# A change to a kernel

A Trainium2 kernel in raw Bass. Each change is traced through the code before it is run; then its result is given, and at the end why.

## The inputs

From the reference program:

~~~python
kernel_name = 'mk_conv_attn_hybrid_d2_conv_nchw128_r4_519542'
~~~

The reference program's inputs, by name, type and shape:

~~~text
x: float32 [8, 32, 16, 16]
L0_conv_offset_w: float32 [18, 32, 3, 3]
L0_conv_offset_b: float32 [18]
L0_conv_weight: float32 [32, 32, 3, 3]
L0_conv_bias: float32 [32]
L1_attn_W_in: float32 [32, 128]
L1_attn_W_delta: float32 [64, 64]
L1_attn_W_B: float32 [64, 64]
L1_attn_W_C: float32 [64, 64]
L1_attn_W_out: float32 [64, 32]
L1_attn_A: float32 [64, 64]
L1_attn_D: float32 [64]
L1_ffn_ffn_w1: float32 [33, 19, 32, 128]
L1_ffn_ffn_b1: float32 [33, 19, 128]
L1_ffn_ffn_w2: float32 [33, 19, 128, 32]
L1_ffn_ffn_b2: float32 [33, 19, 32]
L1_ffn_wq: float32 [33, 19, 32, 32]
L1_ffn_wk: float32 [33, 19, 32, 32]
L1_ffn_wv: float32 [33, 19, 32, 32]
L1_ffn_wo: float32 [33, 19, 32, 32]
L1_ffn_attn_mask: bool [33, 19]
L1_ffn_ffn_mask: bool [33, 19]
~~~

## The kernel

This version passes the check below. Parts that the changes do not touch are left out, as marked.

~~~python
from contextlib import ExitStack
import concourse.bass as bass
from concourse import mybir
B, C, HW = 8, 32, 256
SIDE = 16
PAIRS, HALVES = 4, 2
TAPS = 9
OFFS = 2 * TAPS
DI = 64
LAYERS, OPS, HID = 33, 19, 128
TOK = HALVES * HW
SEQ = PAIRS * HW
GN_EPS = 1e-5
BANK = 512
GROUPS, PER = 4, 16
def columns(sizes):
    at, out = 0, {}
    for name, size in sizes:
        out[name] = (at, at + size)
        at += size
    return out, at
CONST, CONST_W = columns([("offset_b", 1), ("conv_b", 1), ("level", SIDE), ("ident", 128),
                          ("centre", 128), ("pairs", PAIRS), ("onehot", HALVES * (2 * PER - 1)), ("grid", TOK)])
SSM, SSM_W = columns([("w_xs", PAIRS * DI), ("w_delta", 128), ("w_b", 128), ("w_c", 128),
                      ("w_gate", PAIRS * HALVES * 128), ("w_out", HALVES * C), ("a", DI)])
def hybrid_kernel(nc, x, const, offset_w, conv_w, ssm_w, spread_w, masks, steps, w_attn, w_up, w_down, out):
    f32, bf16, i32, u32, u8 = (mybir.dt.float32, mybir.dt.bfloat16, mybir.dt.int32, mybir.dt.uint32, mybir.dt.uint8)
    ALU = mybir.AluOpType
    ACT = mybir.ActivationFunctionType
    AX = mybir.AxisListType
    SCALE = 1.0 / C ** 0.5
    ctx = ExitStack()
    with ctx:
        def sb(name, shape, dt=f32):
            return ctx.enter_context(nc.sbuf_tensor(name, shape, dt))
        def sem(name):
            return ctx.enter_context(nc.semaphore(name))
# ... lines 38 to 51 left out
        t2 = sb("t2", [128, TOK])
# ... lines 53 to 59 left out
        fin = sb("fin", [128, TOK])
# ... lines 61 to 69 left out
        def region(phase, n):
            a = used[phase]
            used[phase] = a + n
            assert used[phase] <= 31 * 1024
            return pool[:, a:a + n]
        PADDED = SIDE + 2
        HATS = 8 * 6 * SIDE
# ... lines 77 to 95 left out
        wat = region("ffn", 128)
        wup = region("ffn", HID + 4)[:, 0:HID + 1]
        wdn = region("ffn", C + 4)[:, 0:C + 1]
# ... lines 99 to 105 left out
        hid = region("ffn", PAIRS * TOK).rearrange("p (q n) -> p q n", q=PAIRS)
# ... lines 107 to 111 left out
        tab = sb("tab", [1, OPS * 3 * LAYERS])
        cand = sb("cand", [1, 3 * LAYERS])
        best = sb("best", [1, 4])
        cur = sb("cur", [1, 1])
        ctl = sb("ctl", [1, 4], i32)
        first_hid = sb("first_hid", [128, 1])
        ps = ctx.enter_context(nc.psum_tensor("ps", [128, 8 * BANK], f32))
        def bank(i, n=1):
            return ps[:, i * BANK:(i + n) * BANK]
        SLOTS = 3
        def on_pool(e):
            return e % GROUPS == GROUPS - 1 and e < DI - 1
        def on_dve_upto(e):
            return sum(not on_pool(i) for i in range(e + 1))
        def slot(e):
            return bank(2 + 2 * ((e + 2) % SLOTS), 2)
# ... lines 128 to 153 left out
        eps_set = sem("eps_set")
        late_scanned, late_prod_ready = sem("late_scanned"), sem("late_prod_ready")
        h_ready, row_done, ctl_step, ctl_words, ctl_ready, ctl_read, held = map(
            sem, ["h_ready", "row_done", "ctl_step", "ctl_words", "ctl_ready", "ctl_read", "held"])
        w_attn_in, w_up_in, w_down_in = sem("w_attn_in"), sem("w_up_in"), sem("w_down_in")
        bd_ready, qkv_done, qv_ready, k_ready, score_done, max_ready, exp_done, probT_done, probT_ready = map(
            sem, ["bd_ready", "qkv_done", "qv_ready", "k_ready", "score_done", "max_ready", "exp_done", "probT_done",
                  "probT_ready"])
        pv_done, ri_wide_ready, ri_turn_done, ri_turned_ready, head_ready, attn_out, attn_step = map(
            sem, ["pv_done", "ri_wide_ready", "ri_turn_done", "ri_turned_ready", "head_ready", "attn_out", "attn_step"])
        relu_table, exp_table = sem("relu_table"), sem("exp_table")
        up_done, act_relu, down_done, step_over = map(sem, ["up_done", "act_relu", "down_done", "step_over"])
        first_up_done, first_relu = sem("first_up_done"), sem("first_relu")
        fin_ready = [sem(f"fin_ready{half}") for half in range(HALVES)]
        out_stored = sem("out_stored")
        block = ctx.enter_context(nc.Block())
        ROWS = 3
        def sampling_chunk(eng, it, j):
            eng.wait_ge(hat_ready, it + 1)
            if it:
                eng.wait_ge(samp_turned, 6 * (it - 1) + 2 * j + 2)
            now = hat[:, it, :, 2 * j:2 * j + 2, :]
            eng.tensor_tensor(samp[j].rearrange("p c (y x) -> p c y x", y=SIDE),
                              now[:, :, 0, :].unsqueeze(3).broadcast_to([128, 8, SIDE, SIDE]),
                              now[:, :, 1, :].unsqueeze(2).broadcast_to([128, 8, SIDE, SIDE]),
                              ALU.mult).then_inc(samp_made[j], 1)
        def column_half(c):
            return slice(c * BANK, (c + 1) * BANK)
        def turn_bank(q):
            return 4 if q == PAIRS - 1 else 2
        def hold(eng, semaphore, value):
            eng.wait_ge(semaphore, value)
            eng.sem_inc(held, 1)
        def load_control(eng, regs):
            eng.load(regs, ctl[0:1, 0:4])
            eng.sem_inc(ctl_read, 1)
        def store(eng, half):
            eng.dma_start(out[half], fin[:, half * HW:(half + 1) * HW]).then_inc(out_stored, 16)
        def control_registers(eng, tag):
            return [eng.alloc_register(f"{tag}_{n}") for n in ("layer", "op", "attn", "ffn")]
        def counters(eng, tag):
            regs = [eng.alloc_register(f"{tag}_{n}") for n in ("steps", "attns", "ffns")]
            for r in regs:
                eng.reg_mov(r, 0)
            return regs
        @block.sync
        def _(sp):
            for half in range(HALVES):
                sp.dma_start(xq[:, half * HW:(half + 1) * HW], x[half]).then_inc(x_in, 16)
            sp.dma_start(offw[:, :], offset_w).then_inc(offw_in, 16)
            sp.dma_start(cst[:, :], const).then_inc(const_in, 16)
            sp.dma_start(convw[:, :], conv_w).then_inc(convw_in, 16)
            sp.dma_start(ssmw[:, :], ssm_w).then_inc(ssmw_in, 16)
            sp.dma_start(spread[:, :], spread_w).then_inc(spread_in, 16)
            sp.dma_start(mask8[:, :], masks).then_inc(ctl_in, 16)
            sp.dma_start(stepno[:, :], steps).then_inc(ctl_in, 16)
            for p, groups in ((0, (0, 1)), (1, (0, 1)), (2, (0, 1)), (0, (2,)), (1, (2,)), (2, (2,)),
                              (0, (3,)), (1, (3,)), (2, (3,))):
                sp.wait_ge(part_ready[p], 2)
                for g in groups:
                    sp.dma_start(stack[32 * p:32 * p + 32, g * SEQ:(g + 1) * SEQ],
                                 pieces[p][32 * g:32 * g + 32, :]).then_inc(stack_in[g], 16)
            regs = control_registers(sp, "sp")
            steps_done, _, _ = counters(sp, "sp")
            layer, op = regs[0], regs[1]
            sp.wait_ge(ctl_ready, 1)
            load_control(sp, regs)
            with sp.While(lambda: sp.snap(layer) < LAYERS):
                with sp.If(sp.snap(steps_done) > 0):
                    hold(sp, step_over, sp.snap(steps_done))
                sp.reg_add(steps_done, steps_done, 1)
                at = sp.snap(sp.snap(layer) * OPS + sp.snap(op), min_val=0, max_val=LAYERS * OPS - 1)
                sp.dma_start(wup, w_up[bass.ds(at, 1), :, :].rearrange("o c n -> (o c) n").unsqueeze(0)
                             .broadcast_to([PAIRS, C, HID + 1])).then_inc(w_up_in, 16)
                sp.dma_start(wdn, w_down[bass.ds(at, 1), :, :].rearrange("o c n -> (o c) n")).then_inc(w_down_in, 16)
                hold(sp, w_up_in, sp.snap(steps_done) * 16)
                hold(sp, w_down_in, sp.snap(steps_done) * 16)
                hold(sp, ctl_ready, sp.snap(steps_done) + 1)
                load_control(sp, regs)
            sp.wait_ge(fin_ready[0], 1)
            store(sp, 0)
            sp.wait_ge(out_stored, 16 * HALVES)
        @block.gpsimd
        def _(pool_e):
            pool_e.memset(ones[:, :], 1.0).then_inc(table_input, 1)
            pool_e.memset(eps[:, :], GN_EPS).then_inc(eps_set, 1)
            pool_e.memset(zero_bf[:, :], 0.0).then_inc(zero_set, 1)
            pool_e.memset(xpad, 0.0).then_inc(pad_zeroed, 1)
            pool_e.memset(wbd[:, :, :], 0.0).then_inc(wbd_zeroed, 1)
            pool_e.wait_ge(spread_in, 16)
            pool_e.tensor_copy(picks[:, :].rearrange("p (j b d) -> p b j d", j=PER, b=HALVES),
                               spread[:, :].rearrange("p (b j) -> p b j", b=HALVES).unsqueeze(3)
                               .broadcast_to([96, HALVES, PER, DI])).then_inc(picks_ready, 1)
            pool_e.wait_ge(const_in, 16)
            onehot = part["onehot"].rearrange("p (b w) -> p b w", b=HALVES)
            pool_e.tensor_copy(chosen[:, 0:2 * PER - 1], onehot[:, 0, :]).then_inc(chosen_ready, 1)
            pool_e.tensor_copy(chosen[:, 2 * PER - 1:], onehot[:, 1, PER - 1:]).then_inc(chosen_ready, 1)
            pool_e.tensor_copy(row0_picks[:, :].rearrange("p (k d) -> p k d", k=GROUPS * HALVES),
                               ident.rearrange("p (k j) -> p k j", j=PER)[:, :, 0].unsqueeze(2)
                               .broadcast_to([128, GROUPS * HALVES, DI])).then_inc(row0_picks_ready, 1)
            for it in range(HALVES * ROWS):
                sampling_chunk(pool_e, it, 2)
            pool_e.wait_ge(c_ready, 1)
            def product(e):
                j, g = divmod(e, GROUPS)
                if j >= 2:
                    pool_e.wait_ge(prod_summed, j - 1)
                pool_e.wait_ge(scanned, e + 1)
                return prod[GROUPS * (j % 2) + g], state[e % GROUPS]
            def added(j):
                e = GROUPS * j + GROUPS - 1
                pool_e.wait_ge(delta_copied, j + 1)
                if j:
                    pool_e.wait_ge(scanned, e - GROUPS + 1)
                pool_e.tensor_tensor(dbx[e % GROUPS], bx, delta_wide[j % 2], ALU.mult).then_inc(pool_dbx_ready, 1)
            pool_e.wait_ge(bx_ready, 1)
            for e in range(DI - 2):
                j, g = divmod(e, GROUPS)
                to, of = product(e)
                pool_e.tensor_tensor(to, of, cn, ALU.mult).then_inc(prod_ready, 1)
                if g == 0 and j < PER - 1:
                    added(j)
            to, of = product(DI - 2)
            for c in range(2):
                pool_e.tensor_tensor(to[:, column_half(c)], of[:, column_half(c)], cn[:, column_half(c)],
                                     ALU.mult).then_inc(late_prod_ready, 1)
        @block.scalar
        def _(act):
            def bring_in(function, n):
                act.activation(unused[:, 0:1], ones[:, :], function).then_inc(act_step, 1)
                act.wait_ge(act_step, n)
# ... lines 285 to 287 left out
            act.wait_ge(gn_var, 2)
            act.activation(gsd[:, :], mv[:, :, 1], ACT.Sqrt, bias=eps[:, :]).then_inc(gn_sd, 1)
            def evacuate_filters(n):
                half, side = divmod(n, 2)
                for two in range(2):
                    act.wait_ge(z_done, 2 * n + two + 1)
                    act.activation(zs[:, half, 2 * two:2 * two + 2, side, :], bank(3 + 2 * two, 2)
                                   .rearrange("p (q k) -> p q k", q=2)[:, :, 0:TAPS * C], ACT.Copy).then_inc(z_ready, 1)
            def hats(i):
                act.wait_ge(hat_abs, i + 1)
                v = hat[:, i, :, :, :].rearrange("p c o y -> p (c o y)")
                act.activation(v, v, ACT.Relu, bias=1.0, scale=-1.0).then_inc(hat_ready, 1)
            evacuate_filters(0)
            evacuate_filters(1)
# ... lines 302 to 316 left out
            def layer_norm(n):
                act.wait_ge(ln_cen, n + 1)
                act.activation(sq[:, :], bank(1), ACT.Square).then_inc(ln_sq, 1)
                act.wait_ge(ln_var, n + 1)
                act.activation(root[:, :], bank(2)[:, 0:16], ACT.Sqrt, bias=eps[:, :]).then_inc(ln_sd, 1)
            layer_norm(0)
            act.wait_ge(xs_done, 1)
# ... lines 324 to 334 left out
            def copy_delta(e):
                j = e // GROUPS
                act.wait_ge(delta_spread, e + 1)
                if j >= 2:
                    act.wait_ge(pool_dbx_ready, j - 1)
                act.activation(delta_wide[j % 2], slot(e), ACT.Copy).then_inc(delta_copied, 1)
            for e in range(DI):
# ... lines 342 to 345 left out
                if on_pool(e):
                    act.wait_ge(delta_copied, j + 1)
                else:
                    act.wait_ge(dbx_ready, on_dve_upto(e))
                act.activation(decay[:, :, 1:HW], decay[:, :, 1:HW], ACT.Exp,
                               scale=wt["a"][:, PER * g + j:PER * g + j + 1]).then_inc(da_ready, 1)
                act.activation(decay[:, :, 0], zero_bf[:, 0:PAIRS], ACT.Copy).then_inc(da_ready, 1)
            act.wait_ge(gate_in_done, 1)
            act.activation(gate, slot(DI - 3), ACT.Silu).then_inc(gate_ready, 1)
            bring_in(ACT.Sqrt, 3)
            layer_norm(1)
            regs = control_registers(act, "act")
            steps_done, attns, ffns = counters(act, "act")
            act.wait_ge(ctl_ready, 1)
            load_control(act, regs)
            with act.While(lambda: act.snap(regs[0]) < LAYERS):
                act.reg_add(steps_done, steps_done, 1)
                with act.If(act.snap(regs[2]) > 0):
                    a = act.snap(attns)
                    at = act.snap(act.snap(regs[0]) * OPS + act.snap(regs[1]), min_val=0, max_val=LAYERS * OPS - 1)
                    act.dma_start(wat, w_attn[bass.ds(at, 1), :, :].rearrange("o c n -> (o c) n").unsqueeze(0)
                                  .broadcast_to([PAIRS, C, 128])).then_inc(w_attn_in, 16)
                    act.activation(unused[:, 1:2], ones[:, :], ACT.Exp).then_inc(exp_table, 1)
                    act.wait_ge(exp_table, a + 1)
                    act.wait_ge(qkv_done, 3 * a + 1)
                    act.activation(qs, bank(0), ACT.Copy).then_inc(qv_ready, 1)
                    act.wait_ge(qkv_done, 3 * a + 3)
                    act.activation(vs, bank(2), ACT.Copy).then_inc(qv_ready, 1)
                    for q in range(PAIRS):
                        act.wait_ge(max_ready, PAIRS * a + q + 1)
                        if q >= 2:
                            act.wait_ge(probT_done, PAIRS * a + q - 1)
                        for c in range(4):
                            i = 4 * q + c
                            act.activation(es[q % 2][:, c, :], bank(4 + 2 * (q % 2), 2)[:, c * HW:(c + 1) * HW],
                                           ACT.Exp, bias=nm[:, i:i + 1], scale=SCALE,
                                           accum_out=sm[:, i:i + 1]).then_inc(exp_done, 1)
                    act.wait_ge(ri_turn_done, a + 1)
                    act.activation(ri_turned, bank(1), ACT.Copy).then_inc(ri_turned_ready, 1)
                    act.reg_add(attns, attns, 1)
                with act.If(act.snap(regs[3]) > 0):
                    f = act.snap(ffns)
                    act.activation(unused[:, 2:3], ones[:, :], ACT.Relu).then_inc(relu_table, 1)
                    act.wait_ge(relu_table, f + 1)
                    act.wait_ge(w_down_in, act.snap(steps_done) * 16)
                    for q in range(PAIRS):
                        act.wait_ge(up_done, PAIRS * f + q + 1)
                        act.activation(hid[:, q, :], bank(4 + q), ACT.Relu, bias=wdn[:, C:C + 1]).then_inc(act_relu, 1)
                    act.wait_ge(down_done, f + 1)
                    act.activation(h[:, :], bank(0), ACT.Identity, bias=wup[:, HID:HID + 1]).then_inc(h_ready, 1)
                    act.reg_add(ffns, ffns, 1)
                hold(act, h_ready, 1 + act.snap(attns) + act.snap(ffns))
                act.sem_inc(step_over, 1)
                hold(act, ctl_ready, act.snap(steps_done) + 1)
                load_control(act, regs)
            act.wait_ge(fin_ready[1], 1)
            store(act, 1)
        @block.vector
        def _(dve):
            made = [0]
            def step(ins):
                ins.then_inc(dve_step, 1)
                made[0] += 1
            def settle():
                dve.wait_ge(dve_step, made[0])
            dve.wait_ge(x_in, 16 * HALVES)
            for half in range(HALVES):
                step(dve.bn_stats(stats[:, half, :], xq[:, half * HW:(half + 1) * HW]))
# ... lines 414 to 430 left out
            dve.wait_ge(const_in, 16)
            dve.scalar_tensor_tensor(off, bank(2), part["offset_b"], part["grid"], ALU.add, ALU.add)\
               .then_inc(off_ready, 1)
            def distances(i):
                kk, half = divmod(i, HALVES)
                pos = bank(1)[:, half * HW:(half + 1) * HW].rearrange("p (c o) -> p c o", c=8)[:, :, 6 * kk:6 * kk + 6]
                v = hat[:, i, :, :, :]
                dve.tensor_tensor(v, pos.unsqueeze(3).broadcast_to([128, 8, 6, SIDE]),
                                  part["level"].unsqueeze(1).unsqueeze(1).broadcast_to([128, 8, 6, SIDE]),
                                  ALU.subtract).then_inc(hat_diff, 1)
                dve.wait_ge(hat_diff, i + 1)
                flat = v.rearrange("p c o y -> p (c o y)")
                dve.scalar_tensor_tensor(flat, flat, -1.0, flat, ALU.mult, ALU.max).then_inc(hat_abs, 1)
            dve.wait_ge(offT_done, 1)
            for half in range(HALVES):
# ... lines 446 to 451 left out
            dve.wait_ge(conv_done, 1)
            dve.tensor_scalar(t1[:, :], bank(0), part["conv_b"], None, ALU.add).then_inc(ln_in, 1)
            def layer_norm(n, dst):
                dve.wait_ge(ln_sq, n + 1)
                step(dve.tensor_copy(cen[:, :], bank(1)))
                dve.wait_ge(ln_sd, n + 1)
                step(dve.reciprocal(inv[:, :], root[:, :]))
                settle()
                dve.tensor_copy(inv_wide[:, :].rearrange("p (k c) -> p k c", k=16),
                                inv[:, :].unsqueeze(2).broadcast_to([128, 16, C])).then_inc(ln_inv, 1)
                dve.wait_ge(ln_turned, n + 1)
                return dve.tensor_tensor(dst[:, :], cen[:, :], bank(2), ALU.mult)
# ... lines 464 to 486 left out
            def added(e):
                dve.wait_ge(delta_spread, e + 1)
                if e >= GROUPS:
                    dve.wait_ge(scanned, e - GROUPS + 1)
                dve.tensor_tensor(dbx[e % GROUPS], bx, slot(e), ALU.mult).then_inc(dbx_ready, 1)
            def scan(e):
                if on_pool(e):
                    dve.wait_ge(pool_dbx_ready, e // GROUPS + 1)
                else:
                    dve.wait_ge(dbx_ready, on_dve_upto(e))
                dve.wait_ge(da_ready, 2 * e + 2)
                if e >= GROUPS:
                    dve.wait_ge(prod_ready, e - GROUPS + 1)
                dve.tensor_tensor_scan(state[e % GROUPS], slot(e), dbx[e % GROUPS], 0.0, ALU.mult, ALU.add)\
                   .then_inc(scanned, 1)
            added(0)
# ... lines 503 to 509 left out
            for c in range(2):
                dve.tensor_tensor_scan(state[-1][:, column_half(c)], slot(DI - 1)[:, column_half(c)],
                                       dbx[-1][:, column_half(c)], 0.0, ALU.mult, ALU.add).then_inc(late_scanned, 1)
                dve.wait_ge(late_scanned, c + 1)
                dve.wait_ge(prod_summed, PER - 2)
# ... lines 515 to 522 left out
            for half in range(HALVES):
                ins = dve.tensor_tensor(t2[:, half * HW:(half + 1) * HW], t1[:, half * HW:(half + 1) * HW],
                                        bank(2)[:, half * HW:(half + 1) * HW], ALU.add)
                if half:
                    ins.then_inc(ln_in, 1)
                else:
                    step(ins)
            settle()
            layer_norm(1, h).then_inc(h_ready, 1)
            regs = control_registers(dve, "dve")
            steps_done, attns, ffns = counters(dve, "dve")
            op_reg = dve.alloc_register("dve_chosen")
            def next_step(n):
                hold(dve, row_done, n + 1)
                c = 6 * n
                row = bank(3)[0:1, 0:OPS]
                dve.max(top[:, :], row).then_inc(ctl_step, 1)
                hold(dve, ctl_step, c + 1)
                dve.max_index(idx[:, :], top[:, :], row).then_inc(ctl_step, 1)
                hold(dve, ctl_step, c + 2)
                dve.load([op_reg], idx[0:1, 0:1])
                op = dve.snap(op_reg, min_val=0, max_val=OPS - 1)
                v = cand[:, :].rearrange("p (s l) -> p s l", s=3)
                dve.scalar_tensor_tensor(v, stepno[:, 0:LAYERS].unsqueeze(1).broadcast_to([1, 3, LAYERS]), cur[:, 0:1],
                                         tab[:, bass.ds(op * (3 * LAYERS), 3 * LAYERS)]
                                         .rearrange("p (s l) -> p s l", s=3), ALU.is_gt, ALU.mult).then_inc(ctl_step, 1)
                dve.wait_ge(ctl_step, c + 3)
                dve.tensor_reduce(best[:, 0:3], v, AX.X, ALU.max).then_inc(ctl_step, 1)
                dve.wait_ge(ctl_step, c + 4)
                dve.tensor_scalar(cur[:, :], best[:, 0:1], -1.0, float(LAYERS), ALU.mult, ALU.add).then_inc(ctl_step, 1)
                dve.wait_ge(ctl_read, 3 * n + 1)
                dve.tensor_scalar(ctl[:, 2:4], best[:, 1:3], best[:, 0:1], None, ALU.is_equal).then_inc(ctl_step, 1)
            def publish(n):
                dve.tensor_copy(ctl[:, 1:2], idx[:, 0:1]).then_inc(ctl_words, 1)
                dve.wait_ge(ctl_step, 6 * n + 5)
                dve.tensor_copy(ctl[:, 0:1], cur[:, :]).then_inc(ctl_words, 1)
                dve.wait_ge(ctl_words, 2 * n + 2)
                dve.wait_ge(ctl_step, 6 * n + 6)
                dve.sem_inc(ctl_ready, 1)
                dve.load(regs, ctl[0:1, 0:4])
            dve.sem_inc(ctl_read, 1)
            next_step(0)
            publish(0)
            with dve.While(lambda: dve.snap(regs[0]) < LAYERS):
                dve.reg_add(steps_done, steps_done, 1)
                with dve.If(dve.snap(regs[2]) > 0):
                    a = dve.snap(attns)
                    dve.wait_ge(w_attn_in, 16 * a + 16)
                    dve.wait_ge(wbd_zeroed, 1)
                    for q in range(PAIRS):
                        s = slice(C * q, C * q + C)
                        dve.tensor_copy(wbd[s, :, s], wat[s, :].rearrange("p (w n) -> p w n", w=4))\
                           .then_inc(bd_ready, 1)
                    dve.wait_ge(qkv_done, 3 * a + 2)
                    dve.tensor_copy(ks, bank(1)).then_inc(k_ready, 1)
                    chain = [0]
                    def attention_step(ins):
                        ins.then_inc(attn_step, 1)
                        chain[0] += 1
                        dve.wait_ge(attn_step, 5 * a + chain[0])
                    def maxima(q):
                        dve.wait_ge(score_done, PAIRS * a + q + 1)
                        m = slice(4 * q, 4 * q + 4)
                        attention_step(dve.tensor_reduce(mx[:, m], bank(4 + 2 * (q % 2), 2)
                                                         .rearrange("p (c k) -> p c k", c=4), AX.X, ALU.max))
                        dve.tensor_scalar(nm[:, m], mx[:, m], -SCALE, None, ALU.mult).then_inc(max_ready, 1)
                    def turned(q):
                        dve.wait_ge(probT_done, PAIRS * a + q + 1)
                        dve.tensor_copy(pt[q % 2], bank(turn_bank(q), 2)).then_inc(probT_ready, 1)
# ... lines 592 to 599 left out
                    dve.tensor_copy(ri_wide.rearrange("p (c q d) -> p c q d", c=4, q=PAIRS),
                                    ri.rearrange("p (q c) -> p c q", q=PAIRS).unsqueeze(3)
                                    .broadcast_to([128, 4, PAIRS, C])).then_inc(ri_wide_ready, 1)
                    turned(PAIRS - 1)
                    dve.wait_ge(ri_turned_ready, a + 1)
                    dve.wait_ge(pv_done, a + 1)
                    dve.tensor_tensor(ot, bank(0), ri_turned, ALU.mult).then_inc(head_ready, 1)
                    dve.wait_ge(attn_out, a + 1)
                    dve.tensor_copy(h[:, :], bank(1)).then_inc(h_ready, 1)
                    dve.reg_add(attns, attns, 1)
                with dve.If(dve.snap(regs[3]) > 0):
                    f = dve.snap(ffns)
                    dve.wait_ge(w_down_in, dve.snap(steps_done) * 16)
                    dve.wait_ge(first_up_done, f + 1)
                    dve.tensor_scalar(first_hid[:, :], bank(1)[:, 0:1], wdn[:, C:C + 1], 0.0, ALU.add, ALU.max)\
                       .then_inc(first_relu, 1)
                    dve.reg_add(ffns, ffns, 1)
                k = dve.snap(steps_done)
                next_step(k)
                publish(k)
            hold(dve, h_ready, 1 + dve.snap(attns) + dve.snap(ffns))
            for half in range(HALVES):
                cols = slice(half * HW, (half + 1) * HW)
                dve.tensor_tensor(fin[:, cols], t2[:, cols], h[:, cols], ALU.add).then_inc(fin_ready[half], 1)
        @block.tensor
        def _(pe):
            def quad(q):
                return slice(C * q, C * q + C)
            def offset_taps(taps):
                for t in taps:
                    dy, dx = divmod(t, 3)
                    ins = pe.matmul(bank(2), offw[:, t * 128:(t + 1) * 128], xpad[:, :, dy:dy + SIDE, dx:dx + SIDE],
                                    start=t == 0, stop=t == TAPS - 1)
                return ins
            def filters(n):
                half, side = divmod(n, 2)
                for q in range(PAIRS):
                    if n > 1 and q == 0:
                        keep_warm(4)
                    if n and q % 2 == 0:
                        pe.wait_ge(z_ready, 2 * n - 1 + q // 2)
                    px = xn[quad(q), half * HW + side * 128:half * HW + side * 128 + 128]
                    ins = pe.matmul(bank(3 + q)[:, 0:TAPS * C], px, convw[quad(q), :], start=True, stop=True)
                    if q % 2:
                        ins.then_inc(z_done, 1)
            def keep_warm(n, at=7):
                for _ in range(n):
                    pe.matmul(bank(at), zero_bf[:, 0:128], zero_bf[:, :], start=True, stop=True)
            pe.wait_ge(zero_set, 1)
            keep_warm(12)
# ... lines 650 to 662 left out
            pe.wait_ge(x_in, 16 * HALVES)
            pe.matmul(bank(0), ident, xq[:, :], start=True, stop=False)
            pe.wait_ge(z_ready, 8)
            def turn(it, j):
                pe.wait_ge(samp_made[j], it + 1)
                for side in range(2):
# ... lines 669 to 671 left out
                    for q in range(2):
                        for hh in range(2):
                            for t in range(2):
                                at = q * BANK + hh * HW + t * 128
                                ins = pe.transpose(bank(2 + 2 * (s % 3), 2)[:, at:at + 128],
                                                   samp[j][:, 4 * t + 2 * side + q, hh * 128:hh * 128 + 128], ident)
                    ins.then_inc(samp_turned, 1)
            def tap_sum(it, j):
                kk, half = divmod(it, HALVES)
                k = 3 * kk + j
                pe.wait_ge(turned_ready, 6 * it + 2 * j + 2)
                for hh in range(2):
                    for q in range(PAIRS):
                        ins = pe.matmul(bank(0)[quad(q), half * HW:(half + 1) * HW],
                                        zs[:, half, q, hh, k * C:(k + 1) * C],
                                        sampT[j][:, q, hh, :], start=False, stop=False)
                ins.then_inc(chunk_summed, 1)
# ... lines 689 to 693 left out
            tap_sum(*chunks[-1])
            pe.matmul(bank(0), zero_bf[:, 0:128], zero_bf[:, :], start=False, stop=True).then_inc(conv_done, 1)
            def layer_norm(n, src):
                pe.wait_ge(ln_in, n + 1)
                pe.matmul(bank(1), part["centre"], src[:, :], start=True, stop=True).then_inc(ln_cen, 1)
                keep_warm(4)
                pe.wait_ge(ln_sq, n + 1)
# ... lines 701 to 709 left out
            layer_norm(0, t1)
            def project(at, weights, inc):
                for c in range(2):
                    pe.matmul(bank(at + c), weights, xs[:, column_half(c)], start=True, stop=True).then_inc(inc, 1)
            pe.wait_ge(ssmw_in, 16)
            pe.wait_ge(ln_out, 1)
# ... lines 716 to 721 left out
            def gate_input(q):
                for half in range(HALVES):
                    at = (HALVES * q + half) * 128
                    ins = pe.matmul(slot(DI - 3)[:, q * HW:(q + 1) * HW], wt["w_gate"][:, at:at + 128],
                                    tn[:, half * HW:(half + 1) * HW], start=half == 0, stop=half == 1)
                return ins
# ... lines 728 to 733 left out
            def spread_row0(g):
                for p in range(3):
                    for c in range(2):
                        if g == 0:
                            pe.wait_ge(part_ready[p], c + 1)
                        ins = pe.matmul(slot(g)[:, column_half(c)], row0_picks[:, g * 128:(g + 1) * 128],
                                        pieces[p][:, column_half(c)], start=p == 0, stop=p == 2)
                ins.then_inc(delta_spread, 1)
            def spread_delta(e):
# ... lines 743 to 754 left out
                for c in range(2):
                    ins = pe.matmul(slot(e)[:, column_half(c)], picks[:, j * 128:(j + 1) * 128],
                                    stack[0:96, g * SEQ + c * BANK:g * SEQ + (c + 1) * BANK], start=True, stop=True)
                ins.then_inc(delta_spread, 1)
            def add_products(j, c):
                for g in range(GROUPS):
                    ins = pe.matmul(bank(c)[quad(g), :], chosen[:, PER - 1 - j:3 * PER - 1 - j],
                                    prod[GROUPS * (j % 2) + g][:, column_half(c)], start=False, stop=j == PER - 1)
                return ins
            for e in range(DI):
                spread_delta(e)
                j, g = divmod(e, GROUPS)
                if e == 2:
                    pe.wait_ge(bx_ready, 1)
                    for c in range(2):
                        pe.matmul(bank(c), zero_bf[:, 0:128], zero_bf[:, :], start=True, stop=False)
                    pe.wait_ge(chosen_ready, 2)
                if j and g == 3:
# ... lines 773 to 786 left out
            for q in range(PAIRS):
                pe.wait_ge(gated_ready, q // 2 + 1)
                for half in range(HALVES):
                    ins = pe.matmul(bank(2)[quad(q), half * HW:(half + 1) * HW],
                                    wt["w_out"][:, half * C:(half + 1) * C],
                                    gated[:, q * HW:(q + 1) * HW], start=True, stop=True)
            ins.then_inc(mix_done, 1)
            layer_norm(1, t2)
            regs = control_registers(pe, "pe")
            steps_done, attns, ffns = counters(pe, "pe")
            def first_token(n):
                pe.wait_ge(h_ready, n)
                pe.matmul(bank(3)[0:1, 0:32], h[:, 0:1], ident[:, 0:C], start=True, stop=True).then_inc(row_done, 1)
            first_token(1)
            keep_warm(14)
            pe.wait_ge(ctl_ready, 1)
            load_control(pe, regs)
            with pe.While(lambda: pe.snap(regs[0]) < LAYERS):
                pe.reg_add(steps_done, steps_done, 1)
                keep_warm(10)
                with pe.If(pe.snap(regs[2]) > 0):
                    a = pe.snap(attns)
                    keep_warm(9)
                    pe.wait_ge(bd_ready, PAIRS * a + PAIRS)
                    pe.wait_ge(h_ready, 1 + a + pe.snap(ffns))
                    for w in range(2):
                        pe.matmul(bank(w), wbd[:, w, :], h[:, :], start=True, stop=True).then_inc(qkv_done, 1)
                    for c in range(4):
                        ins = pe.matmul(bank(2)[:, c * 128:(c + 1) * 128], h[:, c * 128:(c + 1) * 128], wbd[:, 2, :],
                                        start=True, stop=True)
                    ins.then_inc(qkv_done, 1)
                    pe.wait_ge(qv_ready, 2 * a + 1)
                    pe.wait_ge(k_ready, a + 1)
                    def scores(q):
                        if q >= 2:
                            pe.wait_ge(exp_done, 16 * a + 4 * q - 4)
                        for half in range(HALVES):
                            for t in range(2):
                                c0 = half * HW + t * 128
                                ins = pe.matmul(bank(4 + 2 * (q % 2) + half)[:, t * HW:(t + 1) * HW],
                                                qs[quad(q), c0:c0 + 128], ks[quad(q), half * HW:(half + 1) * HW],
                                                start=True, stop=True)
                        ins.then_inc(score_done, 1)
                    def turn_probabilities(q):
                        pe.wait_ge(exp_done, 16 * a + 4 * q + 4)
                        if 0 < q < PAIRS - 1:
                            pe.wait_ge(probT_ready, PAIRS * a + q)
                        for half in range(HALVES):
                            for kt in range(2):
                                for t in range(2):
                                    at = ((half * 2 + kt) * 2 + t) * 128
                                    ins = pe.transpose(bank(turn_bank(q), 2)[:, at:at + 128],
                                                       es[q % 2][:, 2 * half + t, kt * 128:kt * 128 + 128], ident)
                        ins.then_inc(probT_done, 1)
                    def values_times_probabilities(q0):
                        pe.wait_ge(probT_ready, PAIRS * a + q0 + 2)
                        for half in range(HALVES):
                            for kt in range(2):
                                for q in (q0, q0 + 1):
                                    v0 = (2 * half + kt) * 128 + C * q
                                    ins = pe.matmul(bank(0)[quad(q), half * HW:(half + 1) * HW], vs[:, v0:v0 + C],
                                                    pt[q % 2][:, (2 * half + kt) * HW:(2 * half + kt + 1) * HW],
                                                    start=kt == 0, stop=kt == 1)
                        return ins
# ... lines 851 to 859 left out
                    turn_probabilities(3)
                    pe.wait_ge(ri_wide_ready, a + 1)
                    for c in range(4):
                        ins = pe.transpose(bank(1)[:, c * 128:(c + 1) * 128], ri_wide[:, c * 128:(c + 1) * 128], ident)
                    ins.then_inc(ri_turn_done, 1)
                    values_times_probabilities(2).then_inc(pv_done, 1)
                    keep_warm(4)
                    pe.wait_ge(head_ready, a + 1)
                    pe.matmul(bank(1), wbd[:, 3, :], ot, start=True, stop=True).then_inc(attn_out, 1)
                    keep_warm(4)
                    pe.reg_add(attns, attns, 1)
                with pe.If(pe.snap(regs[3]) > 0):
                    f = pe.snap(ffns)
                    pe.wait_ge(w_up_in, pe.snap(steps_done) * 16)
                    pe.wait_ge(h_ready, 1 + pe.snap(attns) + f)
                    pe.matmul(bank(1)[:, 0:1], wup[quad(0), 0:HID], h[quad(0), 0:1], start=True, stop=True)\
                      .then_inc(first_up_done, 1)
                    for q in range(PAIRS):
                        pe.matmul(bank(4 + q), wup[quad(q), 0:HID], h[quad(q), :], start=True, stop=True)\
                          .then_inc(up_done, 1)
                    pe.wait_ge(w_down_in, pe.snap(steps_done) * 16)
                    pe.wait_ge(first_relu, f + 1)
                    pe.matmul(bank(3)[0:1, 0:C], first_hid[:, :], wdn[:, 0:C], start=True, stop=False)
                    pe.matmul(bank(3)[0:1, 0:C], wup[quad(0), HID:HID + 1], ident[quad(0), 0:C], start=False, stop=True)\
                      .then_inc(row_done, 1)
                    for q in range(PAIRS):
                        pe.wait_ge(act_relu, PAIRS * f + q + 1)
                        ins = pe.matmul(bank(0)[quad(q), :], wdn[:, 0:C], hid[:, q, :], start=True, stop=True)
                    ins.then_inc(down_done, 1)
                    pe.reg_add(ffns, ffns, 1)
                with pe.If(pe.snap(regs[3]) < 1):
                    first_token(1 + pe.snap(attns) + pe.snap(ffns))
                keep_warm(6)
                hold(pe, ctl_ready, pe.snap(steps_done) + 1)
                load_control(pe, regs)
def _constants(np):
    level = np.arange(SIDE, dtype=np.float32)
    grid = np.zeros((PAIRS, C, HALVES, SIDE, SIDE), np.float32)
    for k in range(TAPS):
        kh, kw = divmod(k, 3)
# ... lines 900 to 905 left out
    for half in range(HALVES):
        onehot[half, :, half, PER - 1] = 1.0
    return {"pairs": pairs, "onehot": onehot.reshape(128, -1), "level": np.tile(level, (128, 1)),
            "ident": np.eye(128, dtype=np.float32), "centre": centre,
            "grid": grid.reshape(128, TOK)}
def _packed(np, where, width, parts):
    out = np.zeros((128, width), np.float32)
    for name, (a, b) in where.items():
        out[:, a:b] = parts[name]
    return out
def kernel(**inputs):
# ... lines 917 to 921 left out
    def quad_rows(a):
        return np.tile(a, (PAIRS, 1))
    def block_diagonal(a, n):
        out = np.zeros((n, a.shape[0], n, a.shape[1]), a.dtype)
        for i in range(n):
            out[i, :, i] = a
        return out.reshape(n * a.shape[0], n * a.shape[1])
    def group_columns(a):
        bd = block_diagonal(a, HALVES).reshape(128, HALVES, GROUPS, PER)
        return bd.transpose(0, 2, 1, 3).reshape(128, 128)
# ... lines 932 to 941 left out
    for half in range(HALVES):
# ... lines 943 to 945 left out
    for half in range(HALVES):
        w_gate[:, half, :, half] = w_in[:, DI:].reshape(C, GROUPS, PER)
    ssm = {"w_xs": block_diagonal(w_in[:, :DI], PAIRS), "w_delta": group_columns(g["L1_attn_W_delta"]),
           "w_b": block_diagonal(g["L1_attn_W_B"], HALVES), "w_c": block_diagonal(g["L1_attn_W_C"], HALVES),
           "w_gate": block_diagonal(w_gate.reshape(C, -1), PAIRS),
           "w_out": w_out.reshape(128, HALVES * C), "a": np.tile(g["L1_attn_A"].T, (HALVES, 1))}
# ... lines 952 to 954 left out
    w_attn = np.concatenate([g[f"L1_ffn_{w}"].reshape(n, C, C) for w in ("wq", "wk", "wv", "wo")], axis=2)
    w_up = np.concatenate([g["L1_ffn_ffn_w1"].reshape(n, C, HID), g["L1_ffn_ffn_b2"].reshape(n, C, 1)], axis=2)
    w_down = np.concatenate([g["L1_ffn_ffn_w2"].reshape(n, HID, C), g["L1_ffn_ffn_b1"].reshape(n, HID, 1)], axis=2)
    arrays = {
# ... lines 959 to 962 left out
        "spread_dram": np.tile(np.eye(32, dtype=np.float32), (3, 1)).astype(ml_dtypes.bfloat16),
# ... lines 964 to 968 left out
    aps = [nc.dram_tensor(k, a.shape, mybir.dt.from_np(a.dtype), kind="ExternalInput").ap() for k, a in arrays.items()]
    out = nc.dram_tensor("out_dram", (B, C, HW), mybir.dt.float32, kind="ExternalOutput").ap()
# ... lines 971 to 975 left out
~~~

## The check

Each version is built for the chip and then run in the instruction-level simulator with its race detector on. The run must end, and the outputs must be finite and agree with the reference within bounds. A version can fail by a data race, a semaphore race, a deadlock, NaN or inf, wrong values, a read of memory that it has not written, or a refusal by the build. The simulator fills memory that was never written with NaN and refuses most reads of bytes that still belong to an earlier tile.

## Change 1, to the kernel above

~~~diff
--- before.py
+++ after.py
@@ -163,7 +163,7 @@
             sem, ["pv_done", "ri_wide_ready", "ri_turn_done", "ri_turned_ready", "head_ready", "attn_out", "attn_step"])
         relu_table, exp_table = sem("relu_table"), sem("exp_table")
         up_done, act_relu, down_done, step_over = map(sem, ["up_done", "act_relu", "down_done", "step_over"])
-        first_up_done, first_relu = sem("first_up_done"), sem("first_relu")
+        first_up_done, first_relu, dve_relu = sem("first_up_done"), sem("first_relu"), sem("dve_relu")
         fin_ready = [sem(f"fin_ready{half}") for half in range(HALVES)]
         out_stored = sem("out_stored")
         block = ctx.enter_context(nc.Block())
@@ -214,15 +214,22 @@
                     sp.dma_start(stack[32 * p:32 * p + 32, g * SEQ:(g + 1) * SEQ],
                                  pieces[p][32 * g:32 * g + 32, :]).then_inc(stack_in[g], 16)
             regs = control_registers(sp, "sp")
-            steps_done, _, _ = counters(sp, "sp")
+            steps_done, attns, _ = counters(sp, "sp")
             layer, op = regs[0], regs[1]
             sp.wait_ge(ctl_ready, 1)
             load_control(sp, regs)
             with sp.While(lambda: sp.snap(layer) < LAYERS):
+                at = sp.snap(sp.snap(layer) * OPS + sp.snap(op), min_val=0, max_val=LAYERS * OPS - 1)
+                with sp.If(sp.snap(regs[2]) > 0):
+                    with sp.If(sp.snap(attns) > 0):
+                        hold(sp, bd_ready, sp.snap(attns) * PAIRS)
+                    sp.dma_start(wat, w_attn[bass.ds(at, 1), :, :].rearrange("o c n -> (o c) n").unsqueeze(0)
+                                 .broadcast_to([PAIRS, C, 128])).then_inc(w_attn_in, 16)
+                    sp.reg_add(attns, attns, 1)
                 with sp.If(sp.snap(steps_done) > 0):
                     hold(sp, step_over, sp.snap(steps_done))
+                    hold(sp, fin_ready[1], sp.snap(steps_done) + 1)
                 sp.reg_add(steps_done, steps_done, 1)
-                at = sp.snap(sp.snap(layer) * OPS + sp.snap(op), min_val=0, max_val=LAYERS * OPS - 1)
                 sp.dma_start(wup, w_up[bass.ds(at, 1), :, :].rearrange("o c n -> (o c) n").unsqueeze(0)
                              .broadcast_to([PAIRS, C, HID + 1])).then_inc(w_up_in, 16)
                 sp.dma_start(wdn, w_down[bass.ds(at, 1), :, :].rearrange("o c n -> (o c) n")).then_inc(w_down_in, 16)
@@ -230,7 +237,7 @@
                 hold(sp, w_down_in, sp.snap(steps_done) * 16)
                 hold(sp, ctl_ready, sp.snap(steps_done) + 1)
                 load_control(sp, regs)
-            sp.wait_ge(fin_ready[0], 1)
+            hold(sp, fin_ready[0], sp.snap(steps_done) + 1)
             store(sp, 0)
             sp.wait_ge(out_stored, 16 * HALVES)
         @block.gpsimd
@@ -362,9 +369,6 @@
                 act.reg_add(steps_done, steps_done, 1)
                 with act.If(act.snap(regs[2]) > 0):
                     a = act.snap(attns)
-                    at = act.snap(act.snap(regs[0]) * OPS + act.snap(regs[1]), min_val=0, max_val=LAYERS * OPS - 1)
-                    act.dma_start(wat, w_attn[bass.ds(at, 1), :, :].rearrange("o c n -> (o c) n").unsqueeze(0)
-                                  .broadcast_to([PAIRS, C, 128])).then_inc(w_attn_in, 16)
                     act.activation(unused[:, 1:2], ones[:, :], ACT.Exp).then_inc(exp_table, 1)
                     act.wait_ge(exp_table, a + 1)
                     act.wait_ge(qkv_done, 3 * a + 1)
@@ -388,17 +392,18 @@
                     act.activation(unused[:, 2:3], ones[:, :], ACT.Relu).then_inc(relu_table, 1)
                     act.wait_ge(relu_table, f + 1)
                     act.wait_ge(w_down_in, act.snap(steps_done) * 16)
-                    for q in range(PAIRS):
+                    for q in range(1, PAIRS):
                         act.wait_ge(up_done, PAIRS * f + q + 1)
                         act.activation(hid[:, q, :], bank(4 + q), ACT.Relu, bias=wdn[:, C:C + 1]).then_inc(act_relu, 1)
                     act.wait_ge(down_done, f + 1)
+                    hold(act, fin_ready[1], act.snap(steps_done))
                     act.activation(h[:, :], bank(0), ACT.Identity, bias=wup[:, HID:HID + 1]).then_inc(h_ready, 1)
                     act.reg_add(ffns, ffns, 1)
                 hold(act, h_ready, 1 + act.snap(attns) + act.snap(ffns))
                 act.sem_inc(step_over, 1)
                 hold(act, ctl_ready, act.snap(steps_done) + 1)
                 load_control(act, regs)
-            act.wait_ge(fin_ready[1], 1)
+            hold(act, fin_ready[1], act.snap(steps_done) + 1)
             store(act, 1)
         @block.vector
         def _(dve):
@@ -532,6 +537,7 @@
             regs = control_registers(dve, "dve")
             steps_done, attns, ffns = counters(dve, "dve")
             op_reg = dve.alloc_register("dve_chosen")
+            had_ffn = dve.alloc_register("dve_had_ffn")
             def next_step(n):
                 hold(dve, row_done, n + 1)
                 c = 6 * n
@@ -563,8 +569,15 @@
             dve.sem_inc(ctl_read, 1)
             next_step(0)
             publish(0)
+            def sums_with_residual():
+                for half in range(HALVES):
+                    cols = slice(half * HW, (half + 1) * HW)
+                    dve.tensor_tensor(fin[:, cols], t2[:, cols], h[:, cols], ALU.add).then_inc(fin_ready[half], 1)
+            dve.wait_ge(h_ready, 1)
+            sums_with_residual()
             with dve.While(lambda: dve.snap(regs[0]) < LAYERS):
                 dve.reg_add(steps_done, steps_done, 1)
+                dve.reg_mov(had_ffn, regs[3])
                 with dve.If(dve.snap(regs[2]) > 0):
                     a = dve.snap(attns)
                     dve.wait_ge(w_attn_in, 16 * a + 16)
@@ -613,14 +626,21 @@
                     dve.wait_ge(first_up_done, f + 1)
                     dve.tensor_scalar(first_hid[:, :], bank(1)[:, 0:1], wdn[:, C:C + 1], 0.0, ALU.add, ALU.max)\
                        .then_inc(first_relu, 1)
+                    dve.wait_ge(up_done, PAIRS * f + 1)
+                    dve.tensor_scalar(hid[:, 0, :], bank(4), wdn[:, C:C + 1], 0.0, ALU.add, ALU.max).then_inc(dve_relu, 1)
                     dve.reg_add(ffns, ffns, 1)
                 k = dve.snap(steps_done)
                 next_step(k)
                 publish(k)
-            hold(dve, h_ready, 1 + dve.snap(attns) + dve.snap(ffns))
-            for half in range(HALVES):
-                cols = slice(half * HW, (half + 1) * HW)
-                dve.tensor_tensor(fin[:, cols], t2[:, cols], h[:, cols], ALU.add).then_inc(fin_ready[half], 1)
+                with dve.If(dve.snap(had_ffn) > 0):
+                    hold(dve, down_done, dve.snap(ffns))
+                    for half in range(HALVES):
+                        cols = slice(half * HW, (half + 1) * HW)
+                        dve.scalar_tensor_tensor(fin[:, cols], bank(0)[:, cols], wup[:, HID:HID + 1], t2[:, cols],
+                                                 ALU.add, ALU.add).then_inc(fin_ready[half], 1)
+                with dve.If(dve.snap(had_ffn) < 1):
+                    hold(dve, h_ready, 1 + dve.snap(attns) + dve.snap(ffns))
+                    sums_with_residual()
         @block.tensor
         def _(pe):
             def quad(q):
@@ -809,6 +829,7 @@
                     keep_warm(9)
                     pe.wait_ge(bd_ready, PAIRS * a + PAIRS)
                     pe.wait_ge(h_ready, 1 + a + pe.snap(ffns))
+                    hold(pe, fin_ready[1], pe.snap(steps_done))
                     for w in range(2):
                         pe.matmul(bank(w), wbd[:, w, :], h[:, :], start=True, stop=True).then_inc(qkv_done, 1)
                     for c in range(4):
@@ -874,16 +895,24 @@
                     pe.wait_ge(h_ready, 1 + pe.snap(attns) + f)
                     pe.matmul(bank(1)[:, 0:1], wup[quad(0), 0:HID], h[quad(0), 0:1], start=True, stop=True)\
                       .then_inc(first_up_done, 1)
-                    for q in range(PAIRS):
+                    def up(q):
                         pe.matmul(bank(4 + q), wup[quad(q), 0:HID], h[quad(q), :], start=True, stop=True)\
                           .then_inc(up_done, 1)
+                    up(0)
+                    up(1)
                     pe.wait_ge(w_down_in, pe.snap(steps_done) * 16)
                     pe.wait_ge(first_relu, f + 1)
                     pe.matmul(bank(3)[0:1, 0:C], first_hid[:, :], wdn[:, 0:C], start=True, stop=False)
                     pe.matmul(bank(3)[0:1, 0:C], wup[quad(0), HID:HID + 1], ident[quad(0), 0:C], start=False, stop=True)\
                       .then_inc(row_done, 1)
+                    up(2)
+                    up(3)
+                    hold(pe, fin_ready[1], pe.snap(steps_done))
                     for q in range(PAIRS):
-                        pe.wait_ge(act_relu, PAIRS * f + q + 1)
+                        if q == 0:
+                            pe.wait_ge(dve_relu, f + 1)
+                        else:
+                            pe.wait_ge(act_relu, (PAIRS - 1) * f + q)
                         ins = pe.matmul(bank(0)[quad(q), :], wdn[:, 0:C], hid[:, q, :], start=True, stop=True)
                     ins.then_inc(down_done, 1)
                     pe.reg_add(ffns, ffns, 1)
~~~

### Trace

1. The diff, hunk by hunk.
- New semaphore `dve_relu`.
- SP: a counter `attns`; the `wat` load moves to SP behind `bd_ready`; `fin_ready[1]` gates the reload of `wup`/`wdn`; the final wait on `fin_ready[0]` becomes `steps_done + 1`.
- ACT: the `wat` load leaves; the ReLU loop runs q = 1..3; a `fin_ready[1]` hold precedes the write of `h`; the final hold changes.
- DVE: register `had_ffn`; sums into `fin` before the loop; `hid[:, 0, :]` is made from bank 4; at each step's end `fin` comes from bank 0, `wup` and `t2`, or from `t2` and `h`.
- PE: holds on `fin_ready[1]`; up matmuls split 0, 1 then 2, 3; waits on `dve_relu` and `act_relu`.

2. `wat` on SP. Can the load overwrite weights still being copied into `wbd`? On the first attention step `attns` is 0 and there is no earlier reader. On the second, SP holds `bd_ready >= 4`, which all four DVE copies of the first reach. DVE waits `w_attn_in >= 16a + 16`: 16, then 32. The second DMA starts only after DVE passed the first wait, so increments of two loads never mix. `at` uses `regs` loaded after `ctl_ready`. The first load into the region comes after `ctl_ready` 1, the same point at which SP already begins `wup`. Closed by the `bd_ready` hold.

3. Counts of `fin_ready`. The pre-loop sums give 1 on each half. Step s adds one on each half in exactly one branch of `had_ffn`, so after step s the value is s + 1. SP before its register add holds s when entering step s + 1, and waits for s + 1: this protects DVE's read of `wup`. At the end, SP and ACT wait for `steps_done + 1` and store the last sums; with zero steps they wait for 1. `had_ffn` is copied from `regs[3]` before `publish` reloads `regs`, so the branch concerns the right step.

4. Can these holds form a cycle? In step s PE and ACT wait for `fin_ready[1] >= s`, produced by DVE before it enters step s. DVE then needs `first_up_done`, `up_done >= 4f + 1`, and `row_done`. PE issues the first-column matmul, `up(0)` and the row before its hold. `publish` precedes DVE's hold on `down_done`, so SP, ACT and PE can load the next control words. SP's hold for s + 1 needs only DVE's tail of step s, which needs `down_done` from PE. No cycle.

5. ReLU split. `dve_relu` reaches f + 1 for quarter 0. `act_relu` gains 3 per FFN step: at f = 0, q = 1, 2, 3 wait for 1, 2, 3; at f = 1, for 4, 5, 6. ACT still waits for `up_done` 2, 3, 4 and then 6, 7, 8. DVE reads bank 4 after `up_done` 1 or 5, while PE writes banks 5, 6, 7 and 3; those are other banks. PE reads `hid[:, 0, :]` after `dve_relu`, and DVE rewrites it in a later step after `down_done` was met in its tail. DVE's bias column in `wdn` follows its `w_down_in` wait. Counts and owners agree.

6. The new operands of `scalar_tensor_tensor`: one PSUM tensor (bank 0), one SBUF tensor `t2`, a [128, 1] pointer scalar `wup[:, HID:HID + 1]`. DVE itself does not wait on `w_up_in`, but `down_done` comes from PE after PE's `w_up_in` wait, so the bytes are there. The value is down output + b2 + t2, equal to `h + t2`. Legal and right in value.

7. Overwrites of `h` and bank 0 by the following step. ACT's write of `h` holds `fin_ready[1] >= s`, after DVE's earlier sums read `h`. PE's projections into banks 0 and 1 hold the same, and so does the down projection. In a step without FFN DVE holds `h_ready` at `1 + attns + ffns` before it reads `h`. These pairs close.

8. Who reads bank 0 inside one FFN step? ACT: `act.wait_ge(down_done, f + 1)`, `hold(act, fin_ready[1], act.snap(steps_done))`, then `act.activation(h[:, :], bank(0), ACT.Identity, ...)`. DVE: `hold(dve, down_done, dve.snap(ffns))`, then two reads of `bank(0)[:, cols]`. Take the first step with an FFN, s = 1, f = 0. ACT needs `down_done` 1 and `fin_ready[1]` 1; the latter was met by the pre-loop sums. DVE needs `down_done` 1. Both may start on the same increment, on all 128 partitions of bank 0.

9. Is there an order between them by another path? ACT's hold would need value s + 1 to come after DVE's reads, and it asks for s. DVE in the FFN branch does not wait on `h_ready` or `step_over`, which ACT signals after its read. DVE's `next_step` waits on `row_done`, its own `ctl_step`, and `ctl_read`; `ctl_read` at 3(s) + 1 concerns loads made before ACT's read. Nothing orders the two. A middle step s = 10 gives ACT 10 against DVE's later 11, the same gap.

10. Does read against read matter? The Trainium skill's PSUM page says two engines on one bank and quadrant collide, ScalarE read with VectorE read included, with error and wrong data. The printed layer norm orders even such a pair: ACT squares bank 1, and DVE copies it only after `ln_sq`. The score banks are likewise ordered by `max_ready`. The new pair lacks such a wait.

11. Forecast. Semaphore counts, weight reuse, values and the moved load all close. The remaining fault is the unordered ACT and DVE access to bank 0 after `down_done`, present in every FFN step. The forecast is a PSUM bank conflict, reported as a data race; the doubt is only whether the check counts two reads.

Verdict before the run: it fails with a data race (chance of passing: 27 in 100).

### Result

The version failed with a data race.

~~~text
PsumBankConflict: PSUM bank conflict (core 0): Activation READ(ps) and the earlier DVE READ(ps) both use PSUM bank 0, partitions 0-31, and nothing orders them: the earlier instruction is DVE instruction #192 and engine Activation is only synchronized with DVE instructions through #183.
Prior Instruction I-1699 : DVE TensorScalarPtr out=[dt.float32@fin_set:[[512, 128], [1, 256]]] in=[dt.float32@ps_set:[[4096, 128], [1, 256]], dt.float32@pool_set+256:[[31744, 128], [1, 1]], dt.float32@t2_set:[[512, 128], [1, 256]]] op0=AluOpType.add reverse0=False op1=AluOpType.add reverse1=False apply_transpose=False is_tensor_scalar_addr=False is_scalar_tensor_tensor=True is_tensor_tensor_scan=False negate_second_output=False  update:S[fin_ready0]++1
Current Instruction I-930 : ACT Activation out=[dt.float32@h_set:[[512, 128], [1, 512]]] in=[dt.float32@ps_set:[[4096, 128], [1, 512]], dt.float32@pool_set+256:[[31744, 128], [1, 1]], 1, 0] func=ActivationFunctionType.Identity  update:S[h_ready]++1
~~~

## Trying a fix

Steps 8 to 10 found it: DVE instruction #192 is the first-half `scalar_tensor_tensor`, updating `fin_ready0`, and Activation, writing `h`, is synchronized only through #183. ACT's hold must count this step's increment of `fin_ready[1]`; waiting on DVE instead would put the sums behind `h_ready`.

~~~diff
--- before.py
+++ after.py
@@ -397,5 +397,5 @@
                         act.activation(hid[:, q, :], bank(4 + q), ACT.Relu, bias=wdn[:, C:C + 1]).then_inc(act_relu, 1)
                     act.wait_ge(down_done, f + 1)
-                    hold(act, fin_ready[1], act.snap(steps_done))
+                    hold(act, fin_ready[1], act.snap(steps_done) + 1)
                     act.activation(h[:, :], bank(0), ACT.Identity, bias=wup[:, HID:HID + 1]).then_inc(h_ready, 1)
                     act.reg_add(ffns, ffns, 1)
~~~

In step s the value s + 1 is reached only by the second-half sum, so both DVE reads of bank 0 precede ACT's read. The new risk is a cycle: DVE's tail needs `row_done`, earlier control loads and `down_done`, and PE's down projection needs only ReLU results, none of them ACT's new `h`. No cycle follows. A later hidden fault remains possible, but the other holds on `fin_ready` and the bank 4 split recount well. Chance of passing: 86 in 100.

The patched version passed the check.

The run confirms that ACT's read of bank 0 now follows both DVE reads, which cures the fault; the patched version was not run on a chip. It gives up the overlap of ACT's write of `h` with the sums. "Only ReLU results" is false: `hold(pe, fin_ready[1], pe.snap(steps_done))` and `w_down_in` also come first. Neither needs the new `h`, so no cycle follows.

## Why change 1 failed

The Trainium skill's PSUM page gives the rule: two engines may not use one bank and quadrant at once, reads against reads included. The page measured the error and wrong data on trn2, so a chip would be exposed whenever these reads overlap.

Before the change bank 0 had one reader at this point: DVE added `h` from SBUF after `h_ready`.

The trace in hindsight. Steps 8 and 9 decided it, and step 10 supplied the rule that read against read counts. The recount of step 9 holds: at s = 10, ACT asks for 10 against 11. For s = 1 the `ctl_read` wait asks for 4, which is DVE's own increment plus the loads by SP, ACT and PE after `publish(0)`.

The result settles the doubt left in step 11: the checker does report two reads of one bank. The deadlock, weight-reuse and count checks of steps 2 to 7 were not contradicted, and the patched version keeps those lines, apart from the count of ACT's hold named in steps 4 and 7. Step 4's statement that PE issues the row before its hold is true of the hold in the FFN branch only: in a step with attention, PE meets the hold in that branch before the row. DVE's increment to s comes before it enters step s, so the conclusion that there is no cycle stands.

To carry over. When a change makes a second engine read or write a PSUM bank that another engine also uses, and the two share a quadrant, look for an order between the two accesses. Where a wait gives it, check that its count includes this step's access and not only the previous step's.
